# Splitting the last-but-one tile's output stage into column halves across two PSUM banks, with the final evacuations and stores reassigned among ScalarE, VectorE and the two DMA queues

A Trainium2 kernel in raw Bass, reviewed for correctness before it was run.

## The reference

~~~python
import numpy as np
import jax
import jax.numpy as jnp
def _softmax(x, axis=-1):
    return jax.nn.softmax(x, axis=axis)
def _gelu(x):
    return jax.nn.gelu(x, approximate=True)
def _silu(x):
    return jax.nn.silu(x)
def _sigmoid(x):
    return jax.nn.sigmoid(x)
def _layernorm(x, axis=-1, eps=1e-05):
    m = jnp.mean(x, axis=axis, keepdims=True)
    v = jnp.var(x, axis=axis, keepdims=True)
    return (x - m) / jnp.sqrt(v + eps)
def _scatter_add(tgt, idx, src, axis=0):
    return tgt.at[idx].add(src)
def _segment_sum(src, seg, n):
    return jax.ops.segment_sum(src, seg, n)
kernel_name = 'mk_cond_resid_d2_seqx_r4_1a746b'
def setup_inputs(seed: int=0):
    np.random.seed(seed)
    _w = jnp.asarray
    def _rec_inputs():
        import jax
        import jax.numpy as jnp
        _rk = jax.random.key(seed)
        x = -7.109e-05 + 0.9999 * jax.random.normal(jax.random.fold_in(_rk, 1), (32, 64, 512), jnp.float32)
        _lenS = 64 - jax.random.randint(jax.random.fold_in(_rk, 7), (32,), 0, max(1, 64 // 4) + 1, jnp.int32)
        _lenS2 = 64 - jax.random.randint(jax.random.fold_in(_rk, 8), (32,), 0, max(1, 64 // 4) + 1, jnp.int32)
        itok_B_1_198 = jax.random.randint(jax.random.fold_in(_rk, 11), (32,), 1, 199, jnp.int32)
        itok_B_0_6 = jax.random.randint(jax.random.fold_in(_rk, 12), (32,), 0, 7, jnp.int32)
        return (x, itok_B_1_198, itok_B_0_6)
    x, itok_B_1_198, itok_B_0_6 = _rec_inputs()
    def _L0_cond_setup():
        import jax, jax.numpy as jnp
        import numpy as np
        B, C, T = (128, 64, 512)
        S, D = (200, 64)
        key = jax.random.key(seed)
        k1, k2, k3 = jax.random.split(key, 3)
        x = jax.random.normal(k1, (B, C, T), dtype=jnp.float32)
        conditions = jax.random.randint(k2, (B,), 0, S, dtype=jnp.int64)
        weights = jax.random.normal(k3, (S, C, D), dtype=jnp.float32) / jnp.sqrt(jnp.float32(C))
        return {'x': x, 'conditions': conditions, 'weights': weights}
    _L0_cond_all = _L0_cond_setup()
    _L0_cond_in = {k: v for k, v in _L0_cond_all.items() if k in ('weights',)}
    del _L0_cond_all
    def _L1_cond_setup():
        import jax, jax.numpy as jnp
        import numpy as np
        B, T, D_IN, D_OUT = (16, 512, 512, 512)
        N_ADAPTERS, RANK = (8, 16)
        key = jax.random.key(seed)
        k_x, k_w, k_a, k_b, k_s, k_idx = jax.random.split(key, 6)
        x = jax.random.normal(k_x, (B, T, D_IN), dtype=jnp.float32)
        W = jax.random.normal(k_w, (D_OUT, D_IN), dtype=jnp.float32) * (1.0 / np.sqrt(D_IN))
        A = jax.random.normal(k_a, (N_ADAPTERS, RANK, D_IN), dtype=jnp.float32) * 0.02
        Bm = jax.random.normal(k_b, (N_ADAPTERS, D_OUT, RANK), dtype=jnp.float32) * 0.02
        scalings = jnp.ones((N_ADAPTERS,), dtype=jnp.float32)
        adapter_idx = jax.random.randint(k_idx, (B,), 0, N_ADAPTERS, dtype=jnp.int32)
        return {'x': x, 'W': W, 'A': A, 'Bm': Bm, 'scalings': scalings, 'adapter_idx': adapter_idx}
    _L1_cond_all = _L1_cond_setup()
    _L1_cond_in = {k: v for k, v in _L1_cond_all.items() if k in ('W', 'A', 'Bm', 'scalings')}
    del _L1_cond_all
    return {'x': x, 'itok_B_1_198': itok_B_1_198, 'itok_B_0_6': itok_B_0_6, 'L0_cond_weights': _L0_cond_in['weights'], 'L1_cond_W': _L1_cond_in['W'], 'L1_cond_A': _L1_cond_in['A'], 'L1_cond_Bm': _L1_cond_in['Bm'], 'L1_cond_scalings': _L1_cond_in['scalings']}
def reference(x, itok_B_1_198, itok_B_0_6, L0_cond_weights, L1_cond_W, L1_cond_A, L1_cond_Bm, L1_cond_scalings):
    import jax
    import jax.numpy as jnp
    def _L0_cond_ref(x, conditions, weights):
        import jax, jax.numpy as jnp
        import numpy as np
        B, C, T = (128, 64, 512)
        S, D = (200, 64)
        w = weights[conditions]
        return jnp.einsum('bct,bcd->bdt', x, w)
    def _L1_cond_ref(x, W, A, Bm, scalings, adapter_idx):
        import jax, jax.numpy as jnp
        import numpy as np
        B, T, D_IN, D_OUT = (16, 512, 512, 512)
        N_ADAPTERS, RANK = (8, 16)
        H = jnp.einsum('btd,od->bto', x, W)
        A_b = A[adapter_idx]
        B_b = Bm[adapter_idx]
        s_b = scalings[adapter_idx]
        xa = jnp.einsum('btd,brd->btr', x, A_b)
        delta = jnp.einsum('btr,bor->bto', xa, B_b)
        delta = jax.lax.stop_gradient(delta * s_b[:, None, None])
        return H + delta
    x = x + _L0_cond_ref(x, itok_B_1_198, L0_cond_weights)
    x = x + _L1_cond_ref(x, L1_cond_W, L1_cond_A, L1_cond_Bm, L1_cond_scalings, itok_B_0_6)
    return x
_drawn_inputs = setup_inputs
def setup_inputs(seed=0):
    import zlib
    import numpy as np
    out = dict(_drawn_inputs(seed))
    spreads = {'L1_cond_scalings': (1.0, 0.2)}
    factors = {}
    for name, (base, spread) in spreads.items():
        noise = np.random.default_rng([zlib.crc32(name.encode()), seed]).standard_normal(out[name].shape)
        drawn = base * np.exp(spread * noise) if base else spread * noise
        out[name] = jnp.asarray(drawn.astype(out[name].dtype))
    for name, factor in factors.items():
        out[name] = (out[name] * factor).astype(out[name].dtype)
    return out
~~~

## The kernel before

This version passed the check below.

~~~python
from contextlib import ExitStack
import concourse.bass as bass
from concourse import mybir
def adapted_residual_kernel(nc, xt, heads, w0, head_a, head_b, head_c, head_d, w_late_t, a_t, b_t, out):
    fp32 = mybir.dt.float32
    fp32r = mybir.dt.float32r
    int32 = mybir.dt.int32
    ALU = mybir.AluOpType
    ACT = mybir.ActivationFunctionType
    ds = bass.ds
    EARLY = 3
    P, WIDTH = xt.shape[1:]
    TILES = xt.shape[0] + EARLY
    C = w0.shape[1]
    PER = P // C
    K = WIDTH // P
    ADAPTERS, RANK, OUT = b_t.shape
    AC = PER * RANK
    ROW = AC + OUT + AC
    HALF = (OUT + AC) // 2
    LATE = OUT - HALF
    BANK = 512
    GROUPS = 4
    XBUFS = 3
    BBUFS = 4
    WARM_UP = 8
    READ = 2
    LOW_V, LOW_B, LOW_U = 1, 2, 3
    PLAIN = 2
    AHEAD = 6
    FIRST = (AC, 0)
    A_BANK = (1, 0)
    A_AT = BANK - HALF
    Z_PARTS = (((BANK - HALF, 0, HALF), (0, HALF, OUT - HALF)),
               ((BANK - HALF + AC, 0, HALF - AC), (0, HALF - AC, HALF)))
    BANK_AT = (BANK - HALF, 0)
    RAW_A = (AC + LATE, 0)
    HH, HL, LH = 0, 1, 2
    PRODUCTS = [(n, k) for n in (HH, LH, HL) for k in range(K)]
    ROWS = (K - 1, *range(K // 2, K - 1), *range(0, K // 2))
    LOWER, UPPER = (0, K // 2), (K // 2, K)
    HEADS = (head_a, head_b, head_c, head_d)
    HEAD_AT = [sum(h.shape[1] for h in HEADS[:i]) for i in range(len(HEADS) + 1)]
    X_HALF = K // 2 * P
    W_AT = (HEAD_AT[0] + X_HALF, HEAD_AT[2])
    X_AT = ((HEAD_AT[0], HEAD_AT[2] + 2 * HALF), (HEAD_AT[1] + HALF, HEAD_AT[3]),
            (HEAD_AT[3] + X_HALF, HEAD_AT[3] + 2 * X_HALF))
    PIECES = (((0, HALF), LOWER), ((0, HALF), UPPER), ((HALF, OUT), UPPER), ((HALF, OUT), LOWER))
    DIAGONAL = ((1, 2 * P, HALF), (2, 0, P), (3, P, 2 * P), (1, HALF, 3 * P), (0, 3 * P, 4 * P))
    ADDED = (1, 3, 0, 5)
    BATCHES = ((0, 1), (1, 2)) + tuple((t, t + 2) for t in range(2, TILES, 2))
    BATCH_OF = [next(i for i, (a, b) in enumerate(BATCHES) if a <= t < b) for t in range(TILES)]
    ctx = ExitStack()
    with ctx:
        def sb(name, shape, dt):
            return ctx.enter_context(nc.sbuf_tensor(name, shape, dt))
        def ps(name, shape):
            return ctx.enter_context(nc.psum_tensor(name, shape, fp32))
        def sem(name):
            return ctx.enter_context(nc.semaphore(name))
        index_sb = sb("index_sb", [1, 2 * TILES * PER], int32)
        ident = sb("ident", [P, P], fp32)
        own_rank = sb("own_rank", [P, PER, RANK], fp32)
        group_sb = sb("group_sb", [P, GROUPS], fp32)
        warmed = sb("warmed", [1, 1], fp32)
        head = sb("head", [P, HEAD_AT[-1]], fp32)
        w_late = sb("w_late", [P, K, AC + LATE + AC], fp32)
        moving = sb("moving", [P, 2, K, ROW], fp32r)
        a_scales = sb("a_scales", [P, ADAPTERS * K * RANK + ADAPTERS], fp32)
        a_scaled = sb("a_scaled", [P, ADAPTERS, K * RANK], fp32)
        a_table = sb("a_table", [P, ADAPTERS, 2, K * RANK], fp32r)
        b_raw = sb("b_raw", [P, BBUFS, OUT], fp32)
        b_high = sb("b_high", [P, 2, OUT], fp32r)
        b_stack = sb("b_stack", [P, 2, OUT], fp32r)
        x_raw = sb("x_raw", [P, TILES - EARLY, WIDTH], fp32)
        x_high = sb("x_high", [P, XBUFS, WIDTH], fp32r)
        x_low = sb("x_low", [P, XBUFS, WIDTH], fp32r)
        w0_sb = sb("w0_sb", [P, TILES, P], fp32)
        w0_parts = sb("w0_parts", [P, TILES, 2, P], fp32r)
        low_rank = sb("low_rank", [P, 2, PER, RANK, GROUPS], fp32)
        own_low_rank = sb("own_low_rank", [P, PER, RANK], fp32)
        low_rank_parts = sb("low_rank_parts", [P, 2, PER, RANK, GROUPS], fp32r)
        v_high = sb("v_high", [P, 2, P], fp32r)
        v_rest = sb("v_rest", [P, P], fp32)
        v_stack = sb("v_stack", [P, 2, P], fp32r)
        z_high = sb("z_high", [P, 2, OUT], fp32r)
        z_low = sb("z_low", [P, 2, OUT], fp32r)
        z_plain = sb("z_plain", [P, PLAIN, OUT], fp32)
        out_sb = sb("out_sb", [P, TILES, OUT], fp32)
        z_ps = [ps(f"z_ps{i}", [P, 2, BANK]) for i in range(2)]
        out_ps = [ps(f"out_ps{i}", [P, OUT]) for i in range(2)]
        v_ps = [ps(f"v_ps{i}", [P, BANK]) for i in range(2)]
        index_loaded = sem("index_loaded")
        head_loaded = [sem(f"head_loaded{i}") for i in range(len(HEADS))]
        w_late_loaded = sem("w_late_loaded")
        x_loaded = [head_loaded[3]] + [sem(f"x_loaded{t}") for t in range(EARLY, TILES)]
        a_loaded = sem("a_loaded")
        b_loaded = [sem(f"b_loaded{i}") for i in range(BBUFS)]
        w0_loaded = [sem(f"w0_loaded{i}") for i in range(len(BATCHES))]
        ident_step = sem("ident_step")
        ident_ready = sem("ident_ready")
        own_rank_ready = sem("own_rank_ready")
        w0_cleared = sem("w0_cleared")
        w_diag = sem("w_diag")
        w_high_ready = sem("w_high_ready")
        w_low_ready = sem("w_low_ready")
        a_scaled_ready = sem("a_scaled_ready")
        a_high_ready = sem("a_high_ready")
        a_ready = sem("a_ready")
        raw_cols_ready = sem("raw_cols_ready")
        a_cols_ready = sem("a_cols_ready")
        b_high_ready = sem("b_high_ready")
        groups_ready = sem("groups_ready")
        b_stack_ready = sem("b_stack_ready")
        x_high_ready = sem("x_high_ready")
        x_low_ready = sem("x_low_ready")
        w0_added = sem("w0_added")
        w0_high_ready = sem("w0_high_ready")
        w0_low_ready = sem("w0_low_ready")
        a_bank_done = sem("a_bank_done")
        w_bank_done = sem("w_bank_done")
        plain_bank_done = [sem(f"plain_bank_done{t}") for t in range(PLAIN)]
        plain_rank_ready = [sem(f"plain_rank_ready{t}") for t in range(PLAIN)]
        low_rank_ready = sem("low_rank_ready")
        rank_high_ready = sem("rank_high_ready")
        rank_parts_ready = sem("rank_parts_ready")
        v_rest_ready = sem("v_rest_ready")
        v_done = sem("v_done")
        v_high_ready = sem("v_high_ready")
        v_ready = sem("v_ready")
        z_plain_ready = [sem(f"z_plain_ready{t}") for t in range(PLAIN)]
        z_high_ready = [sem("z_high_a_ready"), sem("z_high_w_ready")]
        z_low_ready = [sem("z_low_a_ready"), sem("z_low_w_ready")]
        out_done = sem("out_done")
        out_ready = sem("out_ready")
        last_done = sem("last_done")
        last_ready = sem("last_ready")
        stored = sem("stored")
        a_raw = a_scales[:, 0:ADAPTERS * K * RANK].rearrange("p (a n) -> p a n", a=ADAPTERS)
        scale_sb = a_scales[:, ADAPTERS * K * RANK:]
        A_PART, W_PART = 0, 1
        def x_block(t, k):
            at = X_AT[t][k // (K // 2)] + k % (K // 2) * P
            return head[:, at:at + P]
        def x_of(t):
            return head[:, X_AT[t][0]:X_AT[t][0] + WIDTH] if t < EARLY else x_raw[:, t - EARLY, :]
        def w_rows(p):
            (c0, _), (k0, k1) = PIECES[p]
            if c0:
                return w_late[:, k0:k1, AC:AC + LATE]
            return head[:, W_AT[p]:W_AT[p] + 2 * HALF].rearrange("p (k n) -> p k n", k=K // 2)
        def w_block(k, c0, c1):
            if c0 >= HALF:
                return w_late[:, k, AC + c0 - HALF:AC + c1 - HALF]
            at = W_AT[k // (K // 2)] + k % (K // 2) * HALF
            return head[:, at + c0:at + c1]
        block = ctx.enter_context(nc.Block())
        def read_indices(eng, kind, t, count, tiles):
            _, values = nc.values_load_multi_w_load_instructions(
                index_sb[0:1, PER * (TILES * kind + t):PER * (TILES * kind + t + tiles)], engines=(eng.engine,), min_val=0, max_val=count - 1)
            return [values[PER * i:PER * (i + 1)] for i in range(tiles)]
        def side(t):
            return 0 if t < PLAIN else t % 2
        def bank_of(t, part):
            return A_BANK[side(t)] if part == A_PART else 1 - A_BANK[side(t)]
        def z_part(t, part):
            bank = bank_of(t, part)
            at, col, n = Z_PARTS[side(t)][bank]
            if t < PLAIN and part == A_PART and RAW_A[t] == 0:
                at += AC
            return z_ps[t % 2][:, bank, at:at + n], col, n
        @block.sync
        def _(sync):
            def load_x(t):
                sync.dma_start(x_raw[:, t - EARLY, :], xt[t - EARLY]).then_inc(x_loaded[t - 2], 16)
            def load_w0(which, t):
                for s in range(PER):
                    sync.dma_start(w0_sb[s * C:(s + 1) * C, t, s * C:(s + 1) * C],
                                   w0[ds(which[s], 1), :, :].rearrange("a c d -> (a c) d"),
                                   ).then_inc(w0_loaded[BATCH_OF[t]], 16)
            def store(t):
                sync.wait_ge(out_ready, t + 1)
                sync.dma_start(out[PER * t:PER * (t + 1), :, :].rearrange("s c l -> (s c) l"),
                               out_sb[:, t, :]).then_inc(stored, 16)
            sync.dma_start(index_sb[:], heads.rearrange("(a n) -> a n", a=1)).then_inc(index_loaded, 16)
            sync.dma_start(head[:, HEAD_AT[1]:HEAD_AT[2]], head_b).then_inc(head_loaded[1], 16)
            sync.dma_start(head[:, HEAD_AT[3]:HEAD_AT[4]], head_d).then_inc(head_loaded[3], 16)
            sync.dma_start(w_late[:, :, AC:AC + LATE], w_late_t).then_inc(w_late_loaded, 16)
            sync.wait_ge(index_loaded, 16)
            which = read_indices(sync, 0, 0, w0.shape[0], 2 * READ)
            sync.wait_ge(w0_cleared, 1)
            load_w0(which[0], 0)
            load_w0(which[1], 1)
            load_x(3)
            load_w0(which[2], 2)
            load_w0(which[3], 3)
            for t in range(4, TILES):
                if t % READ == 0:
                    which = read_indices(sync, 0, t, w0.shape[0], READ)
                load_x(t)
                load_w0(which[t % READ], t)
                if t >= AHEAD:
                    store(t - AHEAD)
            for t in range(TILES - AHEAD, TILES - 1):
                store(t)
            last = TILES - 1
            _, col, n = z_part(last, W_PART)
            sync.wait_ge(last_ready, 1)
            sync.dma_start(out[PER * last:, :, col:col + n].rearrange("s c l -> (s c) l"),
                           out_sb[:, last, col:col + n]).then_inc(stored, 16)
        @block.gpsimd
        def _(pool):
            nc.gpsimd.memset(ident[:], 0.0).then_inc(ident_step, 1)
            pool.wait_ge(ident_step, 1)
            nc.gpsimd.affine_select(out=ident[:], in_=ident[:], compare_op=ALU.not_equal, fill=1.0,
                                    base=0, pattern=[[-1, P]], channel_multiplier=1).then_inc(ident_ready, 1)
            def take_a(which, t):
                at = 0 if t % 2 else AC + OUT
                if t >= PLAIN + 2:
                    pool.wait_ge(a_bank_done, t - 1 - PLAIN)
                for s in range(PER):
                    dst = moving[:, :, :, at + s * RANK:at + (s + 1) * RANK].rearrange("p h k r -> p (h k) r")
                    src = a_table[:, ds(which[s], 1), :, :].rearrange("p a h (k r) -> p (a h k) r", k=K)
                    nc.gpsimd.tensor_copy(dst, src.bitcast(fp32)).then_inc(a_cols_ready, 1)
            def load_b(which, t):
                if t >= BBUFS:
                    pool.wait_ge(b_stack_ready, t - BBUFS + 1)
                for s in range(PER):
                    pool.dma_start(b_raw[s * C:(s + 1) * C, t % BBUFS, :],
                                   b_t[ds(which[s], 1), :, :].rearrange("a r (g n) -> (a r) g n", g=1)
                                   .to_broadcast([RANK, GROUPS, OUT]),
                                   ).then_inc(b_loaded[t % BBUFS], 16)
            def add_identity(i):
                first, end = BATCHES[i]
                pool.wait_ge(w0_loaded[i], 16 * PER * (end - first))
                every = ident[:].rearrange("p (a q) -> p a q", a=1).to_broadcast([P, end - first, P])
                nc.gpsimd.tensor_tensor(out=w0_sb[:, first:end, :], in0=w0_sb[:, first:end, :], in1=every,
                                        op=ALU.add).then_inc(w0_added, 1)
            nc.gpsimd.memset(w0_sb[:], 0.0).then_inc(w0_cleared, 1)
            pool.wait_ge(ident_ready, 1)
            pool.wait_ge(index_loaded, 16)
            which = read_indices(pool, 1, 0, ADAPTERS, 2 * READ)
            pool.wait_ge(a_loaded, 16)
            load_b(which[0], 0)
            load_b(which[1], 1)
            add_identity(0)
            add_identity(1)
            load_b(which[2], 2)
            pool.wait_ge(a_ready, 1)
            take_a(which[2], 2)
            load_b(which[3], 3)
            add_identity(BATCH_OF[3])
            take_a(which[3], 3)
            for t in range(4, TILES):
                if t % READ == 0:
                    which = read_indices(pool, 1, t, ADAPTERS, READ)
                else:
                    add_identity(BATCH_OF[t])
                load_b(which[t % READ], t)
                take_a(which[t % READ], t)
        @block.scalar
        def _(act):
            act.dma_start(head[:, HEAD_AT[0]:HEAD_AT[1]], head_a).then_inc(head_loaded[0], 16)
            act.dma_start(head[:, HEAD_AT[2]:HEAD_AT[3]], head_c).then_inc(head_loaded[2], 16)
            act.dma_start(a_scales[:], a_t).then_inc(a_loaded, 16)
            nc.scalar.activation(warmed[:], nc.const_aps.tensor(1.0, [1, 1], fp32), ACT.Copy)
            act.wait_ge(index_loaded, 16)
            first = read_indices(act, 1, 0, ADAPTERS, PLAIN)
            def high_of_w(p):
                (c0, c1), (k0, k1) = PIECES[p]
                if p < 2:
                    act.wait_ge(head_loaded[0], 16)
                    act.wait_ge(head_loaded[p + 1], 16)
                else:
                    act.wait_ge(w_late_loaded, 16)
                if ADDED[p]:
                    act.wait_ge(w_diag, ADDED[p])
                nc.scalar.activation(moving[:, 0, k0:k1, AC + c0:AC + c1], w_rows(p),
                                     ACT.Copy).then_inc(w_high_ready, 1)
            def take_raw_a(t):
                at = RAW_A[t]
                for s in range(PER):
                    dst = w_late[:, :, at + s * RANK:at + (s + 1) * RANK]
                    src = a_raw[:, ds(first[t][s], 1), :].rearrange("p a (k r) -> p (a k) r", k=K)
                    nc.scalar.activation(dst, src, ACT.Copy,
                                         scale=scale_sb[:, ds(first[t][s], 1)]).then_inc(raw_cols_ready, 1)
            def high_of_z(t, part):
                z, col, n = z_part(t, part)
                if part == A_PART:
                    act.wait_ge(low_rank_ready, t - PLAIN + 1)
                else:
                    act.wait_ge(w_bank_done, t + 1)
                if t >= PLAIN + 2:
                    act.wait_ge(out_done, t - 1)
                nc.scalar.activation(z_high[:, t % 2, col:col + n], z, ACT.Copy).then_inc(z_high_ready[part], 1)
            def take_z(t, part):
                z, col, n = z_part(t, part)
                if part == A_PART:
                    act.wait_ge(plain_rank_ready[t], 1)
                else:
                    act.wait_ge(w_bank_done, t + 1)
                nc.scalar.activation(z_plain[:, t, col:col + n], z, ACT.Copy).then_inc(z_plain_ready[t], 1)
            def high_of_b(t):
                act.wait_ge(b_loaded[t % BBUFS], 16 * PER * (t // BBUFS + 1))
                if t >= 2:
                    act.wait_ge(b_stack_ready, t - 1)
                nc.scalar.activation(b_high[:, t % 2, :], b_raw[:, t % BBUFS, :], ACT.Copy,
                                     scale=group_sb[:, LOW_B:LOW_B + 1]).then_inc(b_high_ready, 1)
            def high_of_x(t):
                act.wait_ge(x_loaded[t - 2], 16)
                if t >= PLAIN + XBUFS:
                    act.wait_ge(w_bank_done, t - XBUFS + 1)
                nc.scalar.activation(x_high[:, t % XBUFS, :], x_of(t), ACT.Copy).then_inc(x_high_ready, 1)
            def high_of_v(t):
                act.wait_ge(v_done, t + 1)
                if t >= 2:
                    act.wait_ge(v_ready, t - 1)
                nc.scalar.activation(v_high[:, t % 2, :], v_ps[t % 2][:, 0:P], ACT.Copy,
                                     scale=group_sb[:, LOW_V:LOW_V + 1]).then_inc(v_high_ready, 1)
            def high_of_w0(i):
                first, end = BATCHES[i]
                act.wait_ge(w0_added, i + 1)
                nc.scalar.activation(w0_parts[:, first:end, 0, :], w0_sb[:, first:end, :],
                                     ACT.Copy).then_inc(w0_high_ready, 1)
            def high_of_low_rank(t):
                act.wait_ge(low_rank_ready, t - PLAIN + 1)
                if t >= PLAIN + 2:
                    act.wait_ge(v_done, t - 1)
                each = own_low_rank[:].rearrange("p s (r g) -> p s r g", g=1).to_broadcast([P, PER, RANK, LOW_U])
                nc.scalar.activation(low_rank_parts[:, t % 2, :, :, 0:LOW_U], each, ACT.Copy).then_inc(rank_high_ready, 1)
            def take_out(t):
                act.wait_ge(out_done, t + 1)
                nc.scalar.activation(out_sb[:, t, :], out_ps[t % 2][:], ACT.Copy).then_inc(out_ready, 1)
            high_of_w(0)
            high_of_w(1)
            high_of_x(2)
            take_z(0, W_PART)
            act.wait_ge(a_loaded, 16)
            take_raw_a(0)
            take_z(1, W_PART)
            high_of_w(2)
            high_of_w(3)
            take_raw_a(1)
            act.wait_ge(a_scaled_ready, 1)
            nc.scalar.activation(a_table[:, :, 0, :], a_scaled[:], ACT.Copy).then_inc(a_high_ready, 1)
            take_z(0, A_PART)
            high_of_z(2, W_PART)
            high_of_v(0)
            act.wait_ge(groups_ready, 2)
            high_of_b(0)
            high_of_x(3)
            high_of_b(1)
            take_z(1, A_PART)
            high_of_w0(BATCH_OF[2])
            high_of_v(1)
            take_out(0)
            high_of_low_rank(2)
            high_of_z(2, A_PART)
            high_of_x(4)
            high_of_v(2)
            high_of_b(2)
            take_out(1)
            last = TILES - 1
            for t in range(3, last):
                if t > 3:
                    high_of_z(t - 1, W_PART)
                if t + 2 < TILES:
                    high_of_x(t + 2)
                high_of_low_rank(t)
                high_of_z(t, A_PART)
                high_of_b(t)
                high_of_v(t)
                take_out(t - 1)
                if t % 2:
                    high_of_w0(BATCH_OF[t + 1])
            high_of_z(last - 1, W_PART)
            high_of_b(last)
            high_of_low_rank(last)
            high_of_z(last, A_PART)
            high_of_v(last)
            high_of_z(last, W_PART)
            take_out(last - 1)
            _, col, n = z_part(last, A_PART)
            act.wait_ge(out_done, last + 1)
            nc.scalar.activation(out_sb[:, last, col:col + n], out_ps[last % 2][:, 0:n],
                                 ACT.Copy).then_inc(out_ready, 1)
            act.wait_ge(out_ready, TILES)
            act.dma_start(out[PER * last:, :, col:col + n].rearrange("s c l -> (s c) l"),
                          out_sb[:, last, col:col + n]).then_inc(stored, 16)
            act.wait_ge(stored, 16 * (TILES + 1))
        @block.vector
        def _(dve):
            def add_diagonal(i):
                k, c0, c1 = DIAGONAL[i]
                if c0 >= HALF:
                    dve.wait_ge(w_late_loaded, 16)
                else:
                    dve.wait_ge(head_loaded[(0, 1, 2, 2)[k]], 16)
                diag = w_block(k, c0, c1)
                nc.vector.tensor_tensor(out=diag, in0=diag, in1=ident[:, c0 - ROWS[k] * P:c1 - ROWS[k] * P],
                                        op=ALU.add).then_inc(w_diag, 1)
            def low_of_x(t):
                dve.wait_ge(x_high_ready, t - PLAIN + 1)
                nc.vector.tensor_tensor(out=x_low[:, t % XBUFS, :], in0=x_of(t),
                                        in1=x_high[:, t % XBUFS, :].bitcast(fp32),
                                        op=ALU.subtract).then_inc(x_low_ready, 1)
            def low_of_w(p):
                (c0, c1), (k0, k1) = PIECES[p]
                dve.wait_ge(w_high_ready, p + 1)
                nc.vector.tensor_tensor(out=moving[:, 1, k0:k1, AC + c0:AC + c1], in0=w_rows(p),
                                        in1=moving[:, 0, k0:k1, AC + c0:AC + c1].bitcast(fp32),
                                        op=ALU.subtract).then_inc(w_low_ready, 1)
            def low_of_w0(i):
                first, end = BATCHES[i]
                dve.wait_ge(w0_high_ready, i - BATCH_OF[PLAIN] + 1)
                nc.vector.tensor_tensor(out=w0_parts[:, first:end, 1, :], in0=w0_sb[:, first:end, :],
                                        in1=w0_parts[:, first:end, 0, :].bitcast(fp32),
                                        op=ALU.subtract).then_inc(w0_low_ready, 1)
            def low_of_z(t, part):
                z, col, n = z_part(t, part)
                dve.wait_ge(z_high_ready[part], t - PLAIN + 1)
                if t >= PLAIN + 2:
                    dve.wait_ge(out_done, t - 1)
                nc.vector.tensor_tensor(out=z_low[:, t % 2, col:col + n], in0=z,
                                        in1=z_high[:, t % 2, col:col + n].bitcast(fp32),
                                        op=ALU.subtract).then_inc(z_low_ready[part], 1)
            def low_of_b(t):
                dve.wait_ge(b_high_ready, t + 1)
                if t >= 2:
                    dve.wait_ge(out_done, t - 1)
                nc.vector.tensor_tensor(out=b_stack[:, t % 2, :], in0=b_raw[:, t % BBUFS, :],
                                        in1=b_high[:, t % 2, :].bitcast(fp32),
                                        op=ALU.subtract).then_inc(b_stack_ready, 1)
            def take_low_rank(t):
                if t < PLAIN:
                    dve.wait_ge(plain_bank_done[t], 1)
                else:
                    dve.wait_ge(a_bank_done, t - PLAIN + 1)
                if t >= PLAIN + 1:
                    dve.wait_ge(rank_parts_ready, t - PLAIN)
                at = 0 if t < PLAIN and RAW_A[t] == 0 else A_AT
                u = z_ps[t % 2][:, A_BANK[side(t)], at:at + AC]
                if t < PLAIN:
                    each = u.rearrange("p (s r g) -> p s r g", s=PER, g=1).to_broadcast([P, PER, RANK, LOW_U])
                    own = own_rank[:].rearrange("p s (r g) -> p s r g", g=1).to_broadcast([P, PER, RANK, LOW_U])
                    nc.vector.tensor_tensor(out=low_rank[:, t, :, :, 0:LOW_U], in0=each, in1=own,
                                            op=ALU.mult).then_inc(plain_rank_ready[t], 1)
                else:
                    nc.vector.tensor_tensor(out=own_low_rank[:], in0=u.rearrange("p (s r) -> p s r", s=PER),
                                            in1=own_rank[:], op=ALU.mult).then_inc(low_rank_ready, 1)
            def low_of_low_rank(t):
                dve.wait_ge(rank_high_ready, t - PLAIN + 1)
                nc.vector.tensor_tensor(out=low_rank_parts[:, t % 2, :, :, LOW_U], in0=own_low_rank[:],
                                        in1=low_rank_parts[:, t % 2, :, :, 0].bitcast(fp32),
                                        op=ALU.subtract).then_inc(rank_parts_ready, 1)
            def low_of_v(t):
                dve.wait_ge(v_high_ready, t + 1)
                if t >= 2:
                    dve.wait_ge(out_done, t - 1)
                dst = v_stack[:, t % 2, :] if t < PLAIN else v_rest[:]
                nc.vector.tensor_tensor(out=dst, in0=v_ps[t % 2][:, 0:P], in1=v_high[:, t % 2, :].bitcast(fp32),
                                        op=ALU.subtract).then_inc(v_ready if t < PLAIN else v_rest_ready, 1)
                if t >= PLAIN:
                    dve.wait_ge(v_rest_ready, t - PLAIN + 1)
                    nc.vector.scalar_tensor_tensor(out=v_stack[:, t % 2, :], in0=v_ps[t % 2][:, P:2 * P],
                                                   scalar=group_sb[:, LOW_V:LOW_V + 1], in1=v_rest[:],
                                                   op0=ALU.mult, op1=ALU.add).then_inc(v_ready, 1)
            nc.vector.memset(own_rank[:], 0.0).then_inc(own_rank_ready, 1)
            nc.vector.memset(low_rank[:], 0.0).then_inc(own_rank_ready, 1)
            dve.wait_ge(own_rank_ready, 2)
            for s in range(PER):
                nc.vector.memset(own_rank[s * C:(s + 1) * C, s, :], 1.0).then_inc(own_rank_ready, 1)
            dve.wait_ge(ident_ready, 1)
            for g in (LOW_B, LOW_V):
                rows = ident[:].rearrange("p (a r g) -> p g a r", g=GROUPS, r=RANK)[:, g, :, :]
                nc.vector.tensor_reduce(out=group_sb[:, g:g + 1], in_=rows, axis=mybir.AxisListType.XY,
                                        op=ALU.add).then_inc(groups_ready, 1)
            add_diagonal(0)
            add_diagonal(1)
            add_diagonal(2)
            low_of_w(0)
            low_of_w(1)
            low_of_x(2)
            dve.wait_ge(a_loaded, 16)
            every = scale_sb.rearrange("p (a q) -> p a q", q=1).to_broadcast([P, ADAPTERS, K * RANK])
            nc.vector.tensor_tensor(out=a_scaled[:], in0=a_raw, in1=every, op=ALU.mult).then_inc(a_scaled_ready, 1)
            add_diagonal(3)
            add_diagonal(4)
            low_of_w(2)
            low_of_w(3)
            dve.wait_ge(a_high_ready, 1)
            nc.vector.tensor_tensor(out=a_table[:, :, 1, :], in0=a_scaled[:],
                                    in1=a_table[:, :, 0, :].bitcast(fp32),
                                    op=ALU.subtract).then_inc(a_ready, 1)
            dve.wait_ge(own_rank_ready, 2 + PER)
            take_low_rank(0)
            low_of_z(2, W_PART)
            low_of_v(0)
            low_of_b(0)
            take_low_rank(1)
            low_of_x(3)
            low_of_b(1)
            low_of_v(1)
            low_of_w0(BATCH_OF[2])
            take_low_rank(2)
            low_of_low_rank(2)
            low_of_z(2, A_PART)
            low_of_x(4)
            low_of_v(2)
            low_of_b(2)
            last = TILES - 1
            for t in range(3, last):
                if t > 3:
                    low_of_z(t - 1, W_PART)
                take_low_rank(t)
                low_of_low_rank(t)
                low_of_z(t, A_PART)
                if t + 2 < TILES:
                    low_of_x(t + 2)
                low_of_b(t)
                low_of_v(t)
                if t % 2:
                    low_of_w0(BATCH_OF[t + 1])
            low_of_z(last - 1, W_PART)
            take_low_rank(last)
            low_of_low_rank(last)
            low_of_z(last, A_PART)
            low_of_b(last)
            low_of_v(last)
            low_of_z(last, W_PART)
            _, col, n = z_part(last, W_PART)
            dve.wait_ge(last_done, 1)
            nc.vector.tensor_copy(out_sb[:, last, col:col + n], v_ps[(last + 1) % 2][:, 0:n]).then_inc(last_ready, 1)
        @block.tensor
        def _(pe):
            def z_bank(t, part):
                bank = bank_of(t, part)
                return z_ps[t % 2][:, bank, BANK_AT[bank]:BANK_AT[bank] + HALF]
            def plain_products(t, part, ks):
                for n, k in ks:
                    at = min(RAW_A[t], AC)
                    w = w_late[:, k, at:at + LATE + AC] if part == A_PART else w_block(k, 0, HALF)
                    last = nc.tensor.matmul(z_bank(t, part), x_block(t, k), w, start=(n == 0), stop=(n == K - 1))
                return last
            def products(t, part, which):
                at = FIRST[side(t)] + bank_of(t, part) * HALF
                for n, k in which:
                    x = x_low if n == LH else x_high
                    if (n, k) == (HH, 0):
                        pe.wait_ge(x_high_ready, t - PLAIN + 1)
                    if (n, k) == (LH, 0):
                        pe.wait_ge(x_low_ready, t - PLAIN + 1)
                    last = nc.tensor.matmul(z_bank(t, part), x[:, t % XBUFS, k * P:(k + 1) * P],
                                            moving[:, int(n == HL), k, at:at + HALF],
                                            start=((n, k) == PRODUCTS[0]), stop=((n, k) == PRODUCTS[-1]))
                return last
            def a_bank(t):
                pe.wait_ge(a_cols_ready, PER * (t - PLAIN + 1))
                if t - 2 < PLAIN:
                    pe.wait_ge(z_plain_ready[t - 2], 2)
                else:
                    pe.wait_ge(z_low_ready[A_PART], t - 1 - PLAIN)
                products(t, A_PART, PRODUCTS).then_inc(a_bank_done, 1)
            def w_bank(t, first, end):
                if first == 0 and t - 2 >= PLAIN:
                    pe.wait_ge(z_low_ready[W_PART], t - 1 - PLAIN)
                last = products(t, W_PART, PRODUCTS[first:end])
                if end == len(PRODUCTS):
                    last.then_inc(w_bank_done, 1)
            def weigh_low_rank(t):
                if t < PLAIN:
                    pe.wait_ge(plain_rank_ready[t], 1)
                    pe.wait_ge(w0_added, BATCH_OF[t] + 1)
                else:
                    pe.wait_ge(rank_parts_ready, t - PLAIN + 1)
                    pe.wait_ge(w0_low_ready, BATCH_OF[t] - BATCH_OF[PLAIN] + 1)
                if t >= 2:
                    pe.wait_ge(v_ready, t - 1)
                if t < PLAIN:
                    nc.tensor.matmul(v_ps[t][:, 0:P], low_rank[:, t].rearrange("p s r g -> p (s r g)"),
                                     w0_sb[:, t, :], start=True, stop=True).then_inc(v_done, 1)
                else:
                    nc.tensor.matmul(v_ps[t % 2][:, 0:2 * P],
                                     low_rank_parts[:, t % 2].rearrange("p s r g -> p (s r g)"),
                                     w0_parts[:, t].rearrange("p h n -> p (h n)"),
                                     start=True, stop=True).then_inc(v_done, 1)
            def add_low_rank(t, dst, col, n, stop):
                pe.wait_ge(v_ready, t + 1)
                pe.wait_ge(b_stack_ready, t + 1)
                return nc.tensor.matmul(dst, v_stack[:, t % 2, :], b_stack[:, t % 2, col:col + n],
                                        start=False, stop=stop)
            def plain_layer0(t):
                pe.wait_ge(w0_added, BATCH_OF[t] + 1)
                pe.wait_ge(z_plain_ready[t], 2)
                nc.tensor.matmul(out_ps[t % 2][:], w0_sb[:, t, :], z_plain[:, t, :], start=True, stop=False)
                add_low_rank(t, out_ps[t % 2][:], 0, OUT, True).then_inc(out_done, 1)
            def layer0(t, dst, col, n, parts):
                pe.wait_ge(w0_low_ready, BATCH_OF[t] - BATCH_OF[PLAIN] + 1)
                for part in parts:
                    pe.wait_ge(z_high_ready[part], t - PLAIN + 1)
                nc.tensor.matmul(dst, w0_parts[:, t, 0, :], z_high[:, t % 2, col:col + n], start=True, stop=False)
                nc.tensor.matmul(dst, w0_parts[:, t, 1, :], z_high[:, t % 2, col:col + n], start=False, stop=False)
                add_low_rank(t, dst, col, n, False)
                for part in parts:
                    pe.wait_ge(z_low_ready[part], t - PLAIN + 1)
                return nc.tensor.matmul(dst, w0_parts[:, t, 0, :], z_low[:, t % 2, col:col + n], start=False, stop=True)
            def whole_layer0(t):
                pe.wait_ge(out_ready, t - 1)
                layer0(t, out_ps[t % 2][:], 0, OUT, (A_PART, W_PART)).then_inc(out_done, 1)
            ones = nc.const_aps.tensor(1.0, [P, P], fp32)
            for _ in range(WARM_UP):
                nc.tensor.matmul(v_ps[1][:, 0:P], ones, ones, start=True, stop=True)
            in_turn = list(enumerate(range(K)))
            without_diagonal_first = list(enumerate((*range(K // 2, K), *reversed(range(K // 2)))))
            pe.wait_ge(head_loaded[0], 16)
            plain_products(0, W_PART, in_turn[:1])
            pe.wait_ge(head_loaded[1], 16)
            plain_products(1, W_PART, in_turn[:1])
            pe.wait_ge(w_diag, 1)
            plain_products(0, W_PART, in_turn[1:2])
            plain_products(1, W_PART, in_turn[1:2])
            pe.wait_ge(w_diag, 2)
            plain_products(0, W_PART, in_turn[2:3])
            pe.wait_ge(w_diag, 3)
            plain_products(0, W_PART, in_turn[3:]).then_inc(w_bank_done, 1)
            pe.wait_ge(head_loaded[3], 16)
            plain_products(1, W_PART, in_turn[2:]).then_inc(w_bank_done, 1)
            pe.wait_ge(z_plain_ready[0], 1)
            pe.wait_ge(w_high_ready, 2)
            w_bank(2, 0, 2 * K)
            pe.wait_ge(raw_cols_ready, PER)
            pe.wait_ge(w_late_loaded, 16)
            plain_products(0, A_PART, without_diagonal_first[:2])
            pe.wait_ge(w_diag, 4)
            plain_products(0, A_PART, without_diagonal_first[2:3])
            pe.wait_ge(w_diag, 5)
            plain_products(0, A_PART, without_diagonal_first[3:]).then_inc(plain_bank_done[0], 1)
            pe.wait_ge(w_low_ready, 2)
            w_bank(2, 2 * K, 3 * K)
            weigh_low_rank(0)
            pe.wait_ge(raw_cols_ready, 2 * PER)
            plain_products(1, A_PART, without_diagonal_first).then_inc(plain_bank_done[1], 1)
            plain_layer0(0)
            weigh_low_rank(1)
            pe.wait_ge(w_low_ready, len(PIECES))
            a_bank(2)
            plain_layer0(1)
            weigh_low_rank(2)
            last = TILES - 1
            for t in range(3, last):
                a_bank(t)
                w_bank(t, 0, 2 * K)
                whole_layer0(t - 1)
                weigh_low_rank(t)
                w_bank(t, 2 * K, 3 * K)
            a_bank(last)
            w_bank(last, 0, 2 * K)
            weigh_low_rank(last)
            w_bank(last, 2 * K, 3 * K)
            whole_layer0(last - 1)
            pe.wait_ge(out_ready, last - 1)
            _, col, n = z_part(last, A_PART)
            layer0(last, out_ps[last % 2][:, 0:n], col, n, (A_PART,)).then_inc(out_done, 1)
            pe.wait_ge(v_ready, last)
            _, col, n = z_part(last, W_PART)
            layer0(last, v_ps[(last + 1) % 2][:, 0:n], col, n, (W_PART,)).then_inc(last_done, 1)
def kernel(x, itok_B_1_198, itok_B_0_6, L0_cond_weights, L1_cond_W, L1_cond_A, L1_cond_Bm, L1_cond_scalings):
    import numpy as np
    import concourse.bacc as bacc
    from concourse import mybir as mb
    from concourse.bass_utils import run_bass_kernel_spmd
    n_adapters, rank, d_in = L1_cond_A.shape
    samples, c, _ = x.shape
    P = 128
    K = d_in // P
    per = P // c
    rows = [K - 1, *range(K // 2, K - 1), *range(0, K // 2)]
    out_w = np.asarray(L1_cond_W).shape[0]
    half = (out_w + per * rank) // 2
    xs = np.asarray(x).reshape(samples // per, P, K, P).transpose(0, 3, 2, 1)[:, :, rows, :]
    ws = np.asarray(L1_cond_W).T.reshape(K, P, out_w)[rows].transpose(1, 0, 2)
    def side_by_side(*parts):
        return np.concatenate([a.reshape(P, -1) for a in parts], axis=1)
    low, high = slice(0, K // 2), slice(K // 2, K)
    arrays = {
        "xt": xs[3:].reshape(samples // per - 3, P, d_in),
        "heads": np.concatenate([np.asarray(itok_B_1_198), np.asarray(itok_B_0_6)]),
        "w0": np.asarray(L0_cond_weights),
        "head_a": side_by_side(xs[0][:, low], ws[:, 0, :half]),
        "head_b": side_by_side(ws[:, 1, :half], xs[1][:, low]),
        "head_c": side_by_side(ws[:, high, :half], xs[0][:, high]),
        "head_d": side_by_side(xs[1][:, high], xs[2]),
        "w_late_t": ws[:, :, half:],
        "a_t": np.concatenate([
            np.asarray(L1_cond_A).reshape(n_adapters, rank, K, P)[:, :, rows].transpose(3, 0, 2, 1).reshape(
                P, n_adapters * K * rank),
            np.broadcast_to(np.asarray(L1_cond_scalings), (P, n_adapters))], axis=1),
        "b_t": np.asarray(L1_cond_Bm).transpose(0, 2, 1),
    }
    arrays = {name: np.ascontiguousarray(a) for name, a in arrays.items()}
    out_shape = np.asarray(x).shape
    nc = bacc.Bacc("TRN2", target_bir_lowering=False, num_devices=1)
    args = [nc.dram_tensor(name, a.shape, mb.dt.from_np(a.dtype), kind="ExternalInput").ap()
            for name, a in arrays.items()]
    args.append(nc.dram_tensor("out", out_shape, mb.dt.float32, kind="ExternalOutput").ap())
    adapted_residual_kernel(nc, *args)
    result = run_bass_kernel_spmd(nc, [arrays], core_ids=[0])
    return result.results[0]["out"]
~~~

## The change

The change shortens the tail of the kernel. Layer 0 of tile 14 is computed as two 256-column halves, one in its usual `out_ps` bank and one in a `z_ps` bank that no later tile needs, so ScalarE can evacuate the first half while TensorE computes the second. For tile 15, VectorE now evacuates the part that finishes first and ScalarE the part that finishes last, and ScalarE then issues that final store from its own queue. Three new semaphores carry the extra handoffs, and the closing wait counts one more store.

~~~diff
--- before.py
+++ after.py
@@ -132,9 +132,12 @@
         z_high_ready = [sem("z_high_a_ready"), sem("z_high_w_ready")]
         z_low_ready = [sem("z_low_a_ready"), sem("z_low_w_ready")]
         out_done = sem("out_done")
         out_ready = sem("out_ready")
+        half_done = sem("half_done")
+        half_ready = sem("half_ready")
         last_done = sem("last_done")
+        first_ready = sem("first_ready")
         last_ready = sem("last_ready")
         stored = sem("stored")
         a_raw = a_scales[:, 0:ADAPTERS * K * RANK].rearrange("p (a n) -> p a n", a=ADAPTERS)
         scale_sb = a_scales[:, ADAPTERS * K * RANK:]
@@ -200,15 +203,21 @@
                 load_x(t)
                 load_w0(which[t % READ], t)
                 if t >= AHEAD:
                     store(t - AHEAD)
-            for t in range(TILES - AHEAD, TILES - 1):
+            last = TILES - 1
+            for t in range(TILES - AHEAD, last - 1):
                 store(t)
-            last = TILES - 1
-            _, col, n = z_part(last, W_PART)
-            sync.wait_ge(last_ready, 1)
-            sync.dma_start(out[PER * last:, :, col:col + n].rearrange("s c l -> (s c) l"),
-                           out_sb[:, last, col:col + n]).then_inc(stored, 16)
+            def store_columns(t, col, n):
+                sync.dma_start(out[PER * t:PER * (t + 1), :, col:col + n].rearrange("s c l -> (s c) l"),
+                               out_sb[:, t, col:col + n]).then_inc(stored, 16)
+            sync.wait_ge(half_ready, 1)
+            store_columns(last - 1, 0, OUT // 2)
+            sync.wait_ge(out_ready, last)
+            store_columns(last - 1, OUT // 2, OUT // 2)
+            _, col, n = z_part(last, A_PART)
+            sync.wait_ge(first_ready, 1)
+            store_columns(last, col, n)
         @block.gpsimd
         def _(pool):
             nc.gpsimd.memset(ident[:], 0.0).then_inc(ident_step, 1)
             pool.wait_ge(ident_step, 1)
@@ -378,17 +387,22 @@
             high_of_low_rank(last)
             high_of_z(last, A_PART)
             high_of_v(last)
             high_of_z(last, W_PART)
-            take_out(last - 1)
-            _, col, n = z_part(last, A_PART)
-            act.wait_ge(out_done, last + 1)
-            nc.scalar.activation(out_sb[:, last, col:col + n], out_ps[last % 2][:, 0:n],
+            act.wait_ge(half_done, 1)
+            nc.scalar.activation(out_sb[:, last - 1, 0:OUT // 2], out_ps[(last - 1) % 2][:, 0:OUT // 2],
+                                 ACT.Copy).then_inc(half_ready, 1)
+            act.wait_ge(out_done, last)
+            nc.scalar.activation(out_sb[:, last - 1, OUT // 2:], z_ps[(last - 1) % 2][:, 0, 0:OUT // 2],
                                  ACT.Copy).then_inc(out_ready, 1)
-            act.wait_ge(out_ready, TILES)
+            _, col, n = z_part(last, W_PART)
+            act.wait_ge(last_done, 1)
+            nc.scalar.activation(out_sb[:, last, col:col + n], v_ps[(last + 1) % 2][:, 0:n],
+                                 ACT.Copy).then_inc(last_ready, 1)
+            act.wait_ge(last_ready, 1)
             act.dma_start(out[PER * last:, :, col:col + n].rearrange("s c l -> (s c) l"),
                           out_sb[:, last, col:col + n]).then_inc(stored, 16)
-            act.wait_ge(stored, 16 * (TILES + 1))
+            act.wait_ge(stored, 16 * (TILES + 2))
         @block.vector
         def _(dve):
             def add_diagonal(i):
                 k, c0, c1 = DIAGONAL[i]
@@ -527,11 +541,11 @@
             low_of_z(last, A_PART)
             low_of_b(last)
             low_of_v(last)
             low_of_z(last, W_PART)
-            _, col, n = z_part(last, W_PART)
-            dve.wait_ge(last_done, 1)
-            nc.vector.tensor_copy(out_sb[:, last, col:col + n], v_ps[(last + 1) % 2][:, 0:n]).then_inc(last_ready, 1)
+            _, col, n = z_part(last, A_PART)
+            dve.wait_ge(out_done, last + 1)
+            nc.vector.tensor_copy(out_sb[:, last, col:col + n], out_ps[last % 2][:, 0:n]).then_inc(first_ready, 1)
         @block.tensor
         def _(pe):
             def z_bank(t, part):
                 bank = bank_of(t, part)
@@ -656,9 +670,13 @@
             a_bank(last)
             w_bank(last, 0, 2 * K)
             weigh_low_rank(last)
             w_bank(last, 2 * K, 3 * K)
-            whole_layer0(last - 1)
+            pe.wait_ge(out_ready, last - 2)
+            layer0(last - 1, out_ps[(last - 1) % 2][:, 0:OUT // 2], 0, OUT // 2,
+                   (A_PART, W_PART)).then_inc(half_done, 1)
+            layer0(last - 1, z_ps[(last - 1) % 2][:, 0, 0:OUT // 2], OUT // 2, OUT // 2,
+                   (A_PART, W_PART)).then_inc(out_done, 1)
             pe.wait_ge(out_ready, last - 1)
             _, col, n = z_part(last, A_PART)
             layer0(last, out_ps[last % 2][:, 0:n], col, n, (A_PART,)).then_inc(out_done, 1)
             pe.wait_ge(v_ready, last)
~~~

## The check

The check is the build for the chip, then a run in the instruction-level simulator with its race detector on. The run must end, and the outputs must be finite and agree with the reference within bounds. The ways it can end:

A. it passes
B. a data race: two accesses to the same memory (SBUF, PSUM or DRAM) that nothing orders, a PSUM bank conflict among them
C. a semaphore race: a wait that different increments can meet, or an increment or clear that is not ordered with a wait and can change what the wait sees
D. deadlock or hang: instructions wait on each other for ever, whether the build finds the cycle, the simulator stops, or the run times out
E. NaN or inf turns up in an output or on the way
F. wrong values: finite, but they differ from the reference by more than the check allows
G. a read of memory that was never written or still holds another tile's data, or an access out of bounds
H. the build refuses the kernel: no space, an operand or instruction that the hardware rules do not allow, or a check of the builder such as low-precision accumulation
I. the chip stops the program with an error

## The review, before the run

Numbers used: TILES = 16, last = 15, PER = 2, AC = 32, HALF = 272, OUT = 512. Tile 14 is side 0, so its W part lies in `z_ps[0]` bank 0, columns 240:512, and its A part in bank 1. Tile 15 is side 1: A covers output columns 0:240 and W covers 240:512.

**Reuse of `z_ps[0]` bank 0 (least trusted place).** The second half of tile 14 goes to `z_ps[(last - 1) % 2][:, 0, 0:OUT // 2]`. This overlaps tile 14's own W result in columns 240:256 and shares its bank.
- The readers of that result are `high_of_z(14, W_PART)` on ScalarE and `low_of_z(14, W_PART)` on VectorE.
- The second call's own `z_low_ready` wait comes only before its last matmul, which alone would be too late.
- The first-half call has already executed `pe.wait_ge(z_low_ready[part], t - PLAIN + 1)` for both parts, with value 13. The thirteenth W increment is tile 14's (tiles 2 to 14).
- It also waited for `z_high_ready` at 13. Both readers are therefore finished before the second `start=True` matmul.
- `take_low_rank(14)` reads bank 1. Tile 15 uses `z_ps[1]`, and there is no tile 16. No live data is lost.

**Accumulation bits.** The Trainium skill's page "PSUM — Partial Sum Buffer" says a starting matmul clears the written bits of its whole bank. The W group of tile 14 in that bank is already closed. The two halves use different banks, so neither opening disturbs the other. ScalarE reads back only columns 0:256, all written.

**Bank conflicts.**
- ScalarE reads `out_ps[0]` after `half_done` while TensorE writes `z_ps[0]` bank 0.
- ScalarE reads `z_ps[0]` bank 0 after `out_done` ≥ 15 while TensorE writes `out_ps[1]`.
- VectorE reads `out_ps[1]` after `out_done` ≥ 16 while TensorE writes `v_ps[0]`.
- ScalarE reads `v_ps[0]` after `last_done`.
- Every pair uses different banks, and each read follows the bank's last write.

**Bank reuse before the tail.**
- `out_ps[0]`: `pe.wait_ge(out_ready, last - 2)` is 13, which is `take_out(12)` and matches the old `t - 1`.
- `out_ps[1]`: the wait for 14 is `take_out(13)`.
- `v_ps[0]`: `v_ready` ≥ 15 covers `low_of_v(14)`, which itself follows `high_of_v(14)`.

**Counts.**
- `out_done`: tiles 0 to 13 give 14, the second half of tile 14 gives 15, tile 15's A part gives 16. The first half increments only `half_done`, so older waits keep their meaning.
- `out_ready`: `take_out` of tiles 0 to 13 gives 14, and the second-half copy gives 15. Sync's `wait_ge(out_ready, last)` is 15. Nothing waits for 16 any more.
- `stored`: the main loop stores tiles 0 to 9 and the tail loop 10 to 13, making 14. Two halves of tile 14, one part from sync and one from ScalarE make 18. The closing wait is `16 * (TILES + 2)` = 288 = 18 × 16.
- `half_ready`, `first_ready`, `last_ready` and `last_done` have one increment each and waits for 1.

**Deadlock.** TensorE's tail waits only on work that ScalarE and VectorE finish before their own tail waits. `high_of_z(15, W_PART)` needs `w_bank_done` at 16, issued before tile 14's halves. ScalarE then waits in TensorE's order: `half_done`, `out_done`, `last_done`. Sync's waits follow producer order, and no compute engine waits for sync except ScalarE's closing wait. No cycle exists.

**Stores and SBUF.** Tile 14 is stored as columns 0:256 and 256:512, tile 15 as 0:240 and 240:512. They are disjoint and complete. Each store waits on the copy that fills exactly its columns. ScalarE waits for `last_ready` before its own DMA reads what it wrote.

**Operands.** `z_high`, `z_low` and `b_stack` are sliced by the same `col:col + n`, and tile 14's slots are not rewritten. Output shapes are [128, 256], [128, 240] and [128, 272], within a bank. Only engines with PSUM access evacuate. No PSUM is added, and three semaphores bring the kernel's own to about 80.

**Numerics.** Splitting columns leaves the products and their order for each output element unchanged.

Chances: A 94%, B 2%, C 1%, D 1%, E 0.3%, F 0.7%, G 0.3%, H 0.5%, I 0.2%.

Forecast: A

## The result

The version passed the check. It also gave the right result on a Trainium2 chip.

## An earlier try

An earlier version of this change failed with a data race:

~~~text
PsumBankConflict: PSUM bank conflict (core 0): Activation READ(out_ps0) and the earlier PE WRITE(out_ps0) both use PSUM bank 4, partitions 0-31, and nothing orders them: the earlier instruction is PE instruction #436 and engine Activation is only synchronized with PE instructions through #432. Two engines may not access one 2048-byte PSUM bank within the same 32-partition quadrant at the same time, reads included and whether or not their bytes overlap (here partitions 0-127 on PE and 0-127 on Activation): the bank is one single-ported RAM per partition and the hardware does not arbitrate. On trn2 the NEFF runs to completion and NRT reports TRAINIUM_NC_ERROR_TYPE_PSUM_COLLISION (NRT_EXEC_COMPLETED_WITH_ERR, code 1004), a colliding read can return corrupted data and a colliding Activation or DVE write is mostly dropped; measured for every pairing of a PE write, an Activation read or write and a DVE read or write in one block, clean across quadrants and across banks. Order the two with a semaphore wait, or put them on different banks. (neuron-cc's scheduler fences such pairs, in a pass concourse does not run; Tile serializes the accesses to each PSUM bank.)
[cut]
~~~

From that version to this one:

~~~diff
--- before.py
+++ after.py
@@ -392,7 +392,7 @@
             nc.scalar.activation(out_sb[:, last - 1, 0:OUT // 2], out_ps[(last - 1) % 2][:, 0:OUT // 2],
                                  ACT.Copy).then_inc(half_ready, 1)
             act.wait_ge(out_done, last)
-            nc.scalar.activation(out_sb[:, last - 1, OUT // 2:], out_ps[(last - 1) % 2][:, OUT // 2:],
+            nc.scalar.activation(out_sb[:, last - 1, OUT // 2:], z_ps[(last - 1) % 2][:, 0, 0:OUT // 2],
                                  ACT.Copy).then_inc(out_ready, 1)
             _, col, n = z_part(last, W_PART)
             act.wait_ge(last_done, 1)
@@ -674,7 +674,7 @@
             pe.wait_ge(out_ready, last - 2)
             layer0(last - 1, out_ps[(last - 1) % 2][:, 0:OUT // 2], 0, OUT // 2,
                    (A_PART, W_PART)).then_inc(half_done, 1)
-            layer0(last - 1, out_ps[(last - 1) % 2][:, OUT // 2:], OUT // 2, OUT // 2,
+            layer0(last - 1, z_ps[(last - 1) % 2][:, 0, 0:OUT // 2], OUT // 2, OUT // 2,
                    (A_PART, W_PART)).then_inc(out_done, 1)
             pe.wait_ge(out_ready, last - 1)
             _, col, n = z_part(last, A_PART)
~~~

## Which parts matter

Each of these was run through the same check:

- the change without its part at lines 204 to 210 (from `for t in range(TILES - AHEAD, TILES - 1):`) of the kernel before: failed with a data race ("RaceCondition: Single-core race (core 0) / WRITE(out) without proper synchronization with prior op WRITE(out) that updates stored to 256, but this WRITE only waited on stored >= 144. Both are SDMA packets (numbered per (queue, engine) ring, over the whole run, in the order their producers registered them): prior is packets on HWDGE queue of SP (qSPDynamicHW) engines 0,1,2,3,4,5,6,7,8,9,10,11,12,13,14,15 (#64 on engine 0); current is packets on HWDGE queue of Activation (qActDynamicHW) engines 0,1,2,3,4,5,6,7,8,9,10,11,12,13,14,15 (#3 on engine 0): differ")
- the change without its part at lines 382 to 390 (from `take_out(last - 1)`) of the kernel before: failed with a data race ("PsumBankConflict: PSUM bank conflict (core 0): Activation READ(out_ps1) and the earlier DVE READ(out_ps1) both use PSUM bank 5, partitions 0-31, and nothing orders them: the earlier instruction is DVE instruction #143 and engine Activation is only synchronized with DVE instructions through #141. Two engines may not access one 2048-byte PSUM bank within the same 32-partition quadrant at the same time, reads included and whether or not their bytes overlap (here partitions 0-127 on DVE and 0-127 on Activation): the bank is one single-ported RAM per partitio")
- the change without its part at lines 531 to 533 (from `_, col, n = z_part(last, W_PART)`) of the kernel before: failed with a data race ("PsumBankConflict: PSUM bank conflict (core 0): Activation READ(v_ps0) and the earlier DVE READ(v_ps0) both use PSUM bank 6, partitions 0-31, and nothing orders them: the earlier instruction is DVE instruction #143 and engine Activation is only synchronized with DVE instructions through #142. Two engines may not access one 2048-byte PSUM bank within the same 32-partition quadrant at the same time, reads included and whether or not their bytes overlap (here partitions 0-127 on DVE and 0-127 on Activation): the bank is one single-ported RAM per partition an")

## Why

The pass rests mainly on one rule: each PSUM bank in the tail has one user at a time, and every handover is counted by a semaphore.

**Two halves, two banks.** After `half_done`, ScalarE copies `out_ps[0][:, 0:256]` while TensorE computes the second half of tile 14. No semaphore separates the two, by design, so they need different banks. The second half goes to `z_ps[(last - 1) % 2][:, 0, 0:OUT // 2]`, which is `z_ps[0]` bank 0.

The earlier try settles this point. It kept both halves in `out_ps[0]` with disjoint columns and failed: "Activation READ(out_ps0) and the earlier PE WRITE(out_ps0) both use PSUM bank 4". The fix changed only the second half's home, in the writer and in the reader.

**Reuse of the borrowed bank.** It held tile 14's W result, read by `high_of_z` and `low_of_z`. Before the second half starts, the first `layer0` call has executed `pe.wait_ge(z_low_ready[part], t - PLAIN + 1)` for both parts, with 13. The thirteenth W increment belongs to tile 14.

A second order exists. `weigh_low_rank(last)` waits for `rank_parts_ready` at 14. The fourteenth increment comes from `low_of_low_rank(last)`, which follows `low_of_z(last - 1, W_PART)` in VectorE's program.

Picking `z_ps[1]` instead would have met tile 15's `high_of_z` and `low_of_z` reads, which nothing had ordered by then (not run).

**One reader per final bank.** Reads also collide with reads. VectorE alone takes the tile 15 result in `out_ps[1]`, and ScalarE alone takes the one in `v_ps[0]`.
- With the old ScalarE tail left in, both engines waited for `out_done` at 16, and the check reported Activation and DVE reads of `out_ps1`.
- With the old VectorE tail left in, both waited for `last_done`, and the check reported reads of `v_ps0`.

Earlier readers of the other engine are fenced through TensorE. `pe.wait_ge(out_ready, last - 1)` covers ScalarE's `take_out(13)`. `pe.wait_ge(v_ready, last)` covers VectorE's `low_of_v(14)`.

**Count of `out_done`.** Only the second half increments it, so ScalarE's `act.wait_ge(out_done, last)` means that half is complete. Had the first half incremented it too, that wait could pass while TensorE was still writing the borrowed bank (not run).

**Stores.** Sync writes columns 0:240 of tile 15 and ScalarE writes 240:512. With the old sync part left in, both queues wrote the W columns, and the check reported a race on `out` at `stored` 256, the sixteenth store. By count, that variant also has 17 stores against a closing wait for 18, but the race came first. In the full version 14 + 2 + 2 stores make 18 × 16 = 288.

**Not settled.** No run removed the waits that guard `z_ps[0]` bank 0, so what they hold back is argued only from the code. The three runs with a part left out show the first failure each time, not what else would break. No shown run measures whether the tail became shorter.

## On a chip

A Trainium2 run gave the right result, so the chip agrees at least once. One run without an error does not by itself rule out a collision: the Trainium skill's "PSUM — Partial Sum Buffer" page says that near the edge of the overlap a colliding read can return wrong data without the error being raised. Repeated chip runs and timings are not shown.

## The review in hindsight

The forecast was right. The deciding steps were the bank list ("ScalarE reads `out_ps[0]` after `half_done` while TensorE writes `z_ps[0]` bank 0") and the count of 13 for the last readers of the borrowed bank. The first is exactly where the earlier try failed.

There are two gaps, neither of which changes the forecast, and one redundancy left unmentioned.
- The bank list pairs each reader only with TensorE. "Every pair uses different banks, and each read follows the bank's last write" does not cover ScalarE against VectorE reads, although two of the runs with a part left out failed on just that. The code closes it: each final bank has one reader, and the other engine's earlier reads are fenced by the `out_ready`, `v_ready` and `z_low_ready` waits on TensorE, which the review lists only as guards for bank reuse.
- The deadlock paragraph says "no compute engine waits for sync except ScalarE's closing wait". Compute engines also wait for the loads that sync issues, though every load is issued before sync's changed waits.
- In treating the reuse of `z_ps[0]` bank 0, the review credited only the first half's waits, which suffice there. It did not mention that `weigh_low_rank(last)` already waits for a VectorE step placed after `low_of_z(last - 1, W_PART)`, so the place given the least trust was ordered twice.

## What to carry to other kernels

When an output is split so that one half is read while the next is written, count PSUM banks, not columns: disjoint columns of one bank and quadrant still collide, as the earlier try showed. When final copies are swapped between engines, check reads against reads too, and confirm that each bank has one reader or a wait between two. When stores move between queues, check that their regions are disjoint and cover the output, and recount the closing wait.
